# Two quantized feed-forward blocks around a gated linear-recurrence mixer

A Trainium2 kernel in raw Bass, and a series of changes to it. Each change is traced through the code, then its result is given.

The kernel keeps all of `x` on chip in `resid`, in tiles of 512 rows, and runs a feed-forward pass, a mixer pass and a second feed-forward pass over them. In a feed-forward pass GpSimd normalises a tile, TensorE turns it and runs `fc1` and `fc2` over eight groups, ScalarE applies scale, bias and Silu, and VectorE sums the scaled products in `z_acc`. Operands of the float32r products are split into a high part and a low remainder, the quantized weights only where `wide_flag` is set, and the first two groups of `fc2` run in plain float32. The mixer forms gates with Sigmoid and Tanh, scans a recurrence on VectorE and adds the result to `resid`. Each engine has its own program, and counted semaphores alone order them across engines, with `g_full`, `g_hi`, `y_sb` and the PSUM banks reused in rotation.

## The inputs

The reference program's inputs, by name, type and shape:

~~~text
L0_attn_x: float32 [8, 1024, 256]
L0_attn_Wa: float32 [256, 64]
L0_attn_ba: float32 [64]
L0_attn_Wb: float32 [256, 64]
L0_attn_bb: float32 [64]
L0_attn_Wc: float32 [256, 64]
L0_attn_bc: float32 [64]
L0_attn_Wd: float32 [256, 256]
L0_attn_bd: float32 [256]
L0_attn_Wy: float32 [64, 256]
L0_attn_by: float32 [256]
L0_ffn_ln_gamma: float32 [256]
L0_ffn_ln_beta: float32 [256]
L0_ffn_fc1_q: int32 [256, 1024]
L0_ffn_fc1_scales: float32 [2, 1024]
L0_ffn_fc1_bias: float32 [1024]
L0_ffn_fc2_q: int32 [1024, 256]
L0_ffn_fc2_scales: float32 [8, 256]
L0_ffn_fc2_bias: float32 [256]
~~~

## The kernel

This version passes the check below.

~~~python
from contextlib import ExitStack
import concourse.bass as bass
from concourse import mybir
ALU = mybir.AluOpType
ACT = mybir.ActivationFunctionType
AX = mybir.AxisListType
F32 = mybir.dt.float32
F32R = mybir.dt.float32r
I32 = mybir.dt.int32
P = 128
TILE = 512
SUB = TILE // P
LAG = 4
WIDE = 4096.0
EPS = 1e-5
ZERO_POINT = 128.0
def macaron_kernel(nc, x, wa, ba, wb, bb, wc, bc, wd, bd, wy, by, gamma, beta,
                   q1, s1, b1, q2, s2, b2, out):
    B, S, D = x.shape
    N = wa.shape[1]
    F = q1.shape[1]
    NT = B * S // TILE
    KC = D // P
    FC = F // P
    PAIRS = (NT - 4) // 2
    NATIVE = 2
    SPLIT = FC - NATIVE
    SUMS = SPLIT + 1
    BANKS = (((1, 1, 2, 1, 0, 2, 1, 0), (0, 0, 0, 2, 1, 0, 2, 1)),
             ((2, 2, 1, 2, 0, 1, 2, 0), (0, 0, 0, 1, 2, 0, 1, 2)))
    RESIDUAL_AT = (1, 2)
    STATISTICS_AT = 4
    RSQRT_AT = 6
    NORMALISE_AT = 7
    TURN_AT = (1, 3)
    TURN_OUT_AT = (1, 2, 3, 4)
    LOWER_PART_AT = (3, 5)
    TURN_BACK_AT = (5, 7)
    ADD_AT = (5, 7)
    assert KC == 2 and 2 * N == P and S == 2 * TILE and FC == 8 and NT % 2 == 0
    assert s1.shape[0] == KC and s2.shape[0] == FC
    x_view = x.rearrange("b s d -> (b s) d").rearrange("(t a p) d -> p t a d", p=P, a=SUB)
    out_view = out.rearrange("b s d -> (b s) d").rearrange("(t a p) d -> p t a d", p=P, a=SUB)
    R_S1, R_B1 = 0, KC * FC
    R_S2 = R_B1 + FC
    R_B2 = R_S2 + FC * KC
    R_GAMMA = R_B2 + KC
    R_BETA = R_GAMMA + KC
    R_AB = R_BETA + KC
    R_C = R_AB + 1
    ROWS = R_C + 1
    with ExitStack() as ctx:
        def sb(name, shape, dt=F32):
            return ctx.enter_context(nc.sbuf_tensor(name, shape, dt))
        def sem(name):
            return ctx.enter_context(nc.semaphore(name))
        resid = sb("resid", [P, NT, SUB, D])
        q1_int = sb("q1_int", [P, KC, F], I32)
        q2_int = sb("q2_int", [P, FC, D], I32)
        q1_sb = sb("q1_sb", [P, KC, F], F32R)
        q1_low = sb("q1_low", [P, KC, F], F32R)
        q2_sb = sb("q2_sb", [P, SPLIT, D], F32R)
        q2_low = sb("q2_low", [P, SPLIT, D], F32R)
        w2_full = sb("w2_full", [P, NATIVE, D])
        largest = sb("largest", [P, 4])
        wide_flag = sb("wide_flag", [1, 1], I32)
        wab_sb = sb("wab_sb", [P, KC, 2 * N])
        wd_sb = sb("wd_sb", [P, KC, D])
        wc_parts = sb("wc_parts", [P, KC, 2, N], F32R)
        wy_hi = sb("wy_hi", [P, D], F32R)
        wy_lo = sb("wy_lo", [P, D], F32R)
        bias_parts = sb("bias_parts", [N, 2, D], F32R)
        ones = sb("ones", [N, P], F32R)
        rows = sb("rows", [ROWS, P])
        cols = sb("cols", [P, ROWS])
        ident = sb("ident", [P, P])
        minus_half = sb("minus_half", [P, 2, SUB])
        stats = sb("stats", [P, SUB, 6])
        mean_var = sb("mean_var", [P, SUB, 2])
        neg_mean = sb("neg_mean", [P, SUB])
        var_terms = sb("var_terms", [P, 2, SUB])
        rstd = sb("rstd", [P, 2, SUB])
        shift = sb("shift", [P, 2, SUB])
        res_scale = sb("res_scale", [P, SUB])
        wait_holder = sb("wait_holder", [P, 1])
        silu_table = sb("silu_table", [P, 1])
        xhat = sb("xhat", [P, SUB, D])
        h_full = sb("h_full", [P, KC, TILE])
        h_hi = sb("h_hi", [P, 2, KC, TILE], F32R)
        h_lo = sb("h_lo", [P, 2, KC, TILE], F32R)
        u_sb = sb("u_sb", [P, 2, TILE])
        y_sb = sb("y_sb", [P, 4, TILE])
        g_full = sb("g_full", [P, 2, TILE])
        g_native = sb("g_native", [P, NATIVE, TILE])
        g_hi = sb("g_hi", [P, 4, TILE], F32R)
        g_lo = sb("g_lo", [P, 4, TILE], F32R)
        z_acc = sb("z_acc", [P, 2, KC, TILE])
        s2_wide = z_acc[:, 0, :, :].rearrange("p k n -> p (k n)")[:, 0:NATIVE * D].rearrange(
            "p (g d) -> p g d", g=NATIVE)
        assert FC * D == 2 * KC * TILE
        xn = q2_int[:, :, :].bitcast(F32).rearrange("p g d -> p (g d)")\
            .rearrange("p (b k n) -> p b k n", b=2, k=KC)
        xn_hi, xn_lo = h_hi, h_lo
        a_sb, b_sb, c_sb = u_sb[0:N, :, :], y_sb[0:N, 0:2, :], g_full[0:N, :, :]
        drive, state = y_sb[0:N, 2:4, :], z_acc[0:N, 0, :, :]
        scratch = q1_int[:, :, :].bitcast(F32).rearrange("p k f -> p (k f)").rearrange("p (b n) -> p b n", n=TILE)
        c_part, c_sum, cs_full = (scratch[0:N, i, :] for i in range(3))
        cs_parts = sb("cs_parts", [P, 2, TILE], F32R)
        raw = resid[:, NT - 1, :, :].rearrange("p a d -> p (a d)")
        bias_raw = raw[0:N, 0:2 * D].rearrange("p (b d) -> p b d", b=2)
        wy_raw = raw[:, 2 * D:3 * D]
        wc_raw = raw[:, 3 * D:3 * D + KC * N].rearrange("p (k n) -> p k n", k=KC)
        ps_fc1 = ctx.enter_context(nc.psum_tensor("ps_fc1", [P, 2, KC, TILE], F32))
        ps_z = ctx.enter_context(nc.psum_tensor("ps_z", [P, 3, TILE], F32))
        ps_tr = ctx.enter_context(nc.psum_tensor("ps_tr", [P, TILE], F32))
        ps_tr2 = ps_z[:, 2, :]
        back_banks = (ps_tr[:, :], ps_fc1[:, 0, 0, :])
        ps_ab = ps_z[:, 0, :]
        ps_c = ps_z[:, 1, :]
        ps_mix = ps_fc1
        x_loaded = [sem("x_loaded_even"), sem("x_loaded_odd")]
        rows_zero = sem("rows_zero")
        rows_loaded = sem("rows_loaded")
        mixer_rows_loaded = sem("mixer_rows_loaded")
        q1_loaded = sem("q1_loaded")
        q2_loaded = sem("q2_loaded")
        mixer_loaded = sem("mixer_loaded")
        ident_zero = sem("ident_zero")
        consts_ready = sem("consts_ready")
        rows_turned = sem("rows_turned")
        cols_ready = sem("cols_ready")
        q1_ready = sem("q1_ready")
        q2_ready = sem("q2_ready")
        s2_loaded = sem("s2_loaded")
        w2_int_ready = sem("w2_int_ready")
        w2_ready = sem("w2_ready")
        largest_found = sem("largest_found")
        largest_turned = sem("largest_turned")
        flag_ready = sem("flag_ready")
        wide_full = sem("wide_full")
        wide_ready = sem("wide_ready")
        raw_zero = sem("raw_zero")
        mixer_rounded = sem("mixer_rounded")
        mixer_ready = sem("mixer_ready")
        stored = sem("stored")
        stats_done = sem("stats_done")
        aggr_done = sem("aggr_done")
        terms_ready = sem("terms_ready")
        rstd_ready = sem("rstd_ready")
        shift_ready = sem("shift_ready")
        xhat_ready = sem("xhat_ready")
        resid_scaled = sem("resid_scaled")
        turned = sem("turned")
        turned_out = sem("turned_out")
        h_hi_ready = sem("h_hi_ready")
        h_ready = sem("h_ready")
        fc1_done = sem("fc1_done")
        u_ready = sem("u_ready")
        y_ready = sem("y_ready")
        g_hi_ready = sem("g_hi_ready")
        g_ready = sem("g_ready")
        fc2_done = sem("fc2_done")
        z_added = [sem(f"z{n}_added") for n in range(KC)]
        back_done = sem("back_done")
        ffn_added = sem("ffn_added")
        ab_done = sem("ab_done")
        c_done = sem("c_done")
        a_ready = sem("a_ready")
        b_ready = sem("b_ready")
        c_part_ready = sem("c_part_ready")
        c_sum_ready = sem("c_sum_ready")
        c_ready = sem("c_ready")
        drive_ready = sem("drive_ready")
        state_ready = sem("state_ready")
        cs_ready = sem("cs_ready")
        cs_hi_ready = sem("cs_hi_ready")
        cs_lo_ready = sem("cs_lo_ready")
        xn_ready = sem("xn_ready")
        mix_done = sem("mix_done")
        mix_added = sem("mix_added")
        def col(r):
            return cols[:, r:r + 1]
        def wait(eng, signal, count):
            if type(count) is not int or count > 0:
                eng.wait_ge(signal, count)
        def native(g):
            return g < NATIVE
        def added_after(g):
            return max(g - NATIVE + 2, 1)
        def split_count(ff, g):
            return SPLIT * ff + (g - NATIVE)
        def split_slot(g, par):
            return (g - NATIVE + SPLIT * par) % 4
        def slot_free(step, g):
            return 2 * step - (6 if g - 4 >= NATIVE else 2 * (FC - SPLIT) + 6)
        def bank_of(g, n, par):
            return ps_z[:, BANKS[par][n][g], :]
        def filled_before(bank, g, n, ff, par):
            here = [(j, m) for j in range(FC) for m in range(KC)]
            before = here[:here.index((g, n))] if g < FC else here
            for back, uses, p in ((0, before, par), (1, here, 1 - par)):
                for j, m in reversed(uses):
                    if BANKS[p][m][j] == bank:
                        return m, SUMS * (ff - back) + added_after(j)
        halves = (range(0, SUB // 2), range(SUB // 2, SUB))
        def over_tiles(eng, tile):
            tile(0, 0, 0, 2)
            tile(1, 1, 1, 2)
            with eng.Fori(0, PAIRS) as i:
                tile(2 * i + 2, 0, 2, 2)
                tile(2 * i + 3, 1, 2, 2)
            tile(NT - 2, 0, 2, 1)
            tile(NT - 1, 1, 2, 0)
        def each_tile(tile):
            for t in range(NT):
                tile(t, t % 2, min(t, 2), min(NT - 1 - t, 2))
        block = ctx.enter_context(nc.Block())
        @block.sync
        def _(sp):
            sp.dma_start(resid[:, 0, :, :], x_view[:, 0, :, :]).then_inc(x_loaded[0], 16)
            sp.wait_ge(rows_zero, 1)
            small = [(s1.rearrange("k (c p) -> (k c) p", p=P), R_S1, KC * FC),
                     (b1.rearrange("(c p) -> c p", p=P), R_B1, FC),
                     (s2.rearrange("g (n p) -> (g n) p", p=P), R_S2, FC * KC),
                     (b2.rearrange("(n p) -> n p", p=P), R_B2, KC),
                     (gamma.rearrange("(k p) -> k p", p=P), R_GAMMA, KC),
                     (beta.rearrange("(k p) -> k p", p=P), R_BETA, KC)]
            for src, r, n in small:
                sp.dma_start(rows[r:r + n, :], src).then_inc(rows_loaded, 16)
            sp.dma_start(s2_wide, s2[0:NATIVE, :].rearrange("(o g) d -> o g d", o=1).broadcast_to(
                [P, NATIVE, D])).then_inc(s2_loaded, 16)
            sp.dma_start(resid[:, 1, :, :], x_view[:, 1, :, :]).then_inc(x_loaded[1], 16)
            for dst, src in ((wab_sb[:, :, 0:N], wa), (wab_sb[:, :, N:2 * N], wb), (wc_raw, wc),
                             (wd_sb[:, :, :], wd)):
                sp.dma_start(dst, src.rearrange("(k p) n -> p k n", p=P)).then_inc(mixer_loaded, 16)
            sp.wait_ge(raw_zero, 1)
            for at in (0, N):
                sp.dma_start(wy_raw[at:at + N, :], wy).then_inc(mixer_loaded, 16)
            for at in (0, 32):
                for i, v in enumerate((by, bd)):
                    bias = v.rearrange("(a b n) -> a b n", a=1, b=1).broadcast_to([1, 2, D])
                    sp.dma_start(bias_raw[at + i:at + i + 1, :, :], bias).then_inc(mixer_loaded, 16)
            with sp.Fori(0, NT // 2 - 2) as i:
                for par in range(2):
                    sp.wait_ge(x_loaded[par], 16 * i + 16)
                    sp.dma_start(resid[:, 2 * i + (2 + par), :, :],
                                 x_view[:, 2 * i + (2 + par), :, :]).then_inc(x_loaded[par], 16)
            sp.wait_ge(mixer_ready, 1)
            for par in range(2):
                sp.wait_ge(x_loaded[par], 8 * NT - 16)
                sp.dma_start(resid[:, NT - 2 + par, :, :],
                             x_view[:, NT - 2 + par, :, :]).then_inc(x_loaded[par], 16)
            with sp.Fori(0, NT) as t:
                sp.wait_ge(ffn_added, 2 * t + (2 * NT + 2))
                sp.dma_start(out_view[:, t, :, :], resid[:, t, :, :]).then_inc(stored, 16)
            sp.wait_ge(stored, 16 * NT)
        @block.gpsimd
        def _(pool):
            nc.gpsimd.memset(rows[:, :], 0.0).then_inc(rows_zero, 1)
            nc.gpsimd.memset(ident[:, :], 0.0).then_inc(ident_zero, 1)
            pool.wait_ge(ident_zero, 1)
            nc.gpsimd.affine_select(out=ident[:, :], in_=ident[:, :], compare_op=ALU.not_equal, fill=1.0,
                                    base=0, pattern=[[-1, P]], channel_multiplier=1).then_inc(consts_ready, 1)
            pool.wait_ge(consts_ready, 1)
            nc.gpsimd.memset(minus_half[:, :, :], -0.5).then_inc(consts_ready, 1)
            pool.wait_ge(consts_ready, 2)
            nc.gpsimd.memset(bias_raw, 0.0).then_inc(raw_zero, 1)
            for v, r, at in ((ba, R_AB, 0), (bb, R_AB, N), (bc, R_C, N)):
                pool.dma_start(rows[r:r + 1, at:at + N],
                               v.rearrange("(a n) -> a n", a=1)).then_inc(mixer_rows_loaded, 16)
            def rsqrt(ln, twice):
                pool.wait_ge(aggr_done, ln + 1)
                wait(pool, xhat_ready, ln)
                n = 2 if twice else 1
                if twice:
                    nc.gpsimd.tensor_scalar(var_terms[:, 0, :], mean_var[:, :, 1], 1.0 + EPS, EPS * EPS,
                                            ALU.mult, ALU.add)
                    nc.gpsimd.tensor_scalar(var_terms[:, 1, :], mean_var[:, :, 1], 4.0, 4.0 * EPS,
                                            ALU.mult, ALU.add)
                else:
                    nc.gpsimd.tensor_scalar(var_terms[:, 0, :], mean_var[:, :, 1], 1.0, EPS, ALU.mult, ALU.add)
                nc.gpsimd.tensor_scalar(neg_mean[:, :], mean_var[:, :, 0], -1.0, 0.0, ALU.mult,
                                        ALU.add).then_inc(terms_ready, 1)
                pool.wait_ge(terms_ready, ln + 1)
                nc.gpsimd.tensor_tensor(rstd[:, 0:n, :], var_terms[:, 0:n, :], minus_half[:, 0:n, :],
                                        ALU.pow).then_inc(rstd_ready, 1)
                pool.wait_ge(rstd_ready, ln + 1)
                if twice:
                    nc.gpsimd.tensor_scalar(res_scale[:, :], rstd[:, 1, :], 1.0, 1.0, ALU.mult, ALU.add)
                means = neg_mean[:, :].rearrange("p (o a) -> p o a", o=1).broadcast_to([P, n, SUB])
                nc.gpsimd.tensor_tensor(shift[:, 0:n, :], rstd[:, 0:n, :], means, ALU.mult).then_inc(shift_ready, 1)
            def normalise(ln, t, blocks=range(SUB)):
                if blocks[0] == 0:
                    pool.wait_ge(shift_ready, ln + 1)
                    wait(pool, turned, 2 * ln)
                for a in blocks:
                    last = nc.gpsimd.tensor_scalar(xhat[:, a, :], resid[:, t, a, :], rstd[:, 0, a:a + 1],
                                                   shift[:, 0, a:a + 1], ALU.mult, ALU.add)
                if blocks[-1] == SUB - 1:
                    last.then_inc(xhat_ready, 1)
            def residual(ln, t, blocks=range(SUB)):
                if blocks[0] == 0:
                    pool.wait_ge(xhat_ready, ln + 1)
                for a in blocks:
                    last = nc.gpsimd.tensor_scalar(resid[:, t, a, :], resid[:, t, a, :], res_scale[:, a:a + 1],
                                                   shift[:, 1, a:a + 1], ALU.mult, ALU.add)
                if blocks[-1] == SUB - 1:
                    last.then_inc(resid_scaled, 1)
            def h_low(ln, ff, par, c):
                pool.wait_ge(h_hi_ready, 2 * ff + (c + 1))
                wait(pool, fc1_done, FC * ff - FC)
                nc.gpsimd.tensor_tensor(h_lo[:, par, c, :], h_full[:, c, :], h_hi[:, par, c, :].bitcast(F32),
                                        ALU.subtract).then_inc(h_ready, 1)
            def g_low(ff, g, par):
                if native(g):
                    return
                step, slot = FC * ff + g, split_slot(g, par)
                pool.wait_ge(g_hi_ready, step + 1)
                wait(pool, fc2_done, slot_free(step, g))
                nc.gpsimd.tensor_tensor(g_lo[:, slot, :], g_full[:, g % 2, :], g_hi[:, slot, :].bitcast(F32),
                                        ALU.subtract).then_inc(g_ready, 1)
            def xn_low(t, par, c):
                pool.wait_ge(turned_out, 2 * t + (2 * NT + c + 1))
                nc.gpsimd.tensor_tensor(xn_lo[:, par, c, :], xn[:, par, c, :], xn_hi[:, par, c, :].bitcast(F32),
                                        ALU.subtract).then_inc(xn_ready, 1)
            def cs_low(t, par):
                pool.wait_ge(cs_hi_ready, t + 1)
                if t == NT - 2:
                    pool.wait_ge(resid_scaled, NT + 1)
                elif t == NT - 1:
                    pool.wait_ge(h_ready, 2 * NT + 2)
                else:
                    pool.wait_ge(xn_ready, 2 * t + 4)
                nc.gpsimd.tensor_tensor(cs_parts[N:2 * N, par, :], cs_full, cs_parts[0:N, par, :].bitcast(F32),
                                        ALU.subtract).then_inc(cs_lo_ready, 1)
                pool.wait_ge(cs_lo_ready, t + 1)
            def feed_forward(ff0, ln0):
                def tile(t, par, before, behind):
                    ff, ln = t + ff0, t + ln0
                    for f in range(FC):
                        if f >= 1:
                            g_low(ff, f - 1, par)
                        elif before:
                            g_low(ff - 1, FC - 1, 1 - par)
                        if f in LOWER_PART_AT:
                            if behind >= 1:
                                h_low(ln + 1, ff + 1, 1 - par, LOWER_PART_AT.index(f))
                            elif ff0 == 0:
                                xn_low(0, 0, LOWER_PART_AT.index(f))
                        if behind >= 2 or ff0 == 0:
                            t2, twice = (t + 2, True) if behind >= 2 else (1 - behind, False)
                            if f == RSQRT_AT:
                                rsqrt(ln + 2, twice)
                            if f == NORMALISE_AT:
                                normalise(ln + 2, t2)
                        if behind >= 1 and f in RESIDUAL_AT:
                            residual(ln + 1, t + 1, halves[RESIDUAL_AT.index(f)])
                if ff0 == 0:
                    rsqrt(ln0, True)
                    normalise(ln0, 0)
                    residual(ln0, 0)
                    for c in range(KC):
                        h_low(ln0, ff0, 0, c)
                    rsqrt(ln0 + 1, True)
                    normalise(ln0 + 1, 1)
                    pool.wait_ge(s2_loaded, 16)
                    pool.wait_ge(w2_int_ready, 1)
                    nc.gpsimd.tensor_tensor(w2_full[:, :, :], w2_full[:, :, :], s2_wide,
                                            ALU.mult).then_inc(w2_ready, 1)
                each_tile(tile)
                g_low(ff0 + NT - 1, FC - 1, 1)
            feed_forward(0, 0)
            def mixer_tile(t, par, before, behind):
                if before:
                    cs_low(t - 1, 1 - par)
                twice = behind < 2
                rsqrt(t + (NT + 2), twice)
                for c in range(KC):
                    if behind:
                        xn_low(t + 1, 1 - par, c)
                    else:
                        h_low(2 * NT, NT, 0, c)
                if behind == 1:
                    residual(t + (NT + 2), 0)
            each_tile(mixer_tile)
            cs_low(NT - 1, 1)
            feed_forward(NT, 2 * NT)
        @block.scalar
        def _(act):
            act.dma_start(q1_int[:, :, :], q1.rearrange("(k p) f -> p k f", p=P)).then_inc(q1_loaded, 16)
            act.dma_start(q2_int[:, :, :], q2.rearrange("(g p) d -> p g d", p=P)).then_inc(q2_loaded, 16)
            act.wait_ge(consts_ready, 2)
            nc.scalar.activation(silu_table[:, :], minus_half[:, 0, 0:1], ACT.Silu)
            act.wait_ge(q1_loaded, 16)
            nc.scalar.activation(q1_sb[:, :, :], q1_int[:, :, :], ACT.Copy, bias=-ZERO_POINT).then_inc(q1_ready, 1)
            act.wait_ge(rows_turned, 1)
            nc.scalar.activation(cols[:, :], ps_tr2[:, 0:ROWS], ACT.Copy).then_inc(cols_ready, 1)
            act.wait_ge(q2_loaded, 16)
            nc.scalar.activation(q2_sb[:, :, :], q2_int[:, NATIVE:FC, :], ACT.Copy,
                                 bias=-ZERO_POINT).then_inc(q2_ready, 1)
            act.wait_ge(cols_ready, 1)
            def affine(ln, ff, par, c, outs=(0, 1), bank=ps_tr):
                if 0 in outs:
                    act.wait_ge(turned, 2 * ln + (c + 1))
                    wait(act, h_ready, 2 * ff + (c - 1))
                    nc.scalar.activation(h_full[:, c, :], bank[:, :], ACT.Identity, bias=col(R_BETA + c),
                                         scale=col(R_GAMMA + c)).then_inc(turned_out, 1)
                if 1 in outs:
                    act.wait_ge(turned_out, 2 * ln + (c + 1))
                    wait(act, fc1_done, FC * ff - FC)
                    nc.scalar.activation(h_hi[:, par, c, :], h_full[:, c, :], ACT.Copy).then_inc(h_hi_ready, 1)
            def first_group(step, f):
                act.wait_ge(fc1_done, step + 1)
                wait(act, y_ready, step - 1)
                nc.scalar.activation(u_sb[:, f % 2, :], ps_fc1[:, f % 2, 0, :], ACT.Identity,
                                     bias=col(R_B1 + f), scale=col(R_S1 + f)).then_inc(u_ready, 1)
            def first_sum(ff, par):
                for n in range(KC):
                    act.wait_ge(fc2_done, 2 * (FC * ff + (NATIVE - 1)) + (n + 1))
                    wait(act, back_done, 2 * ff - 2)
                    nc.scalar.activation(z_acc[:, par, n, :], bank_of(NATIVE - 1, n, par), ACT.Identity,
                                         bias=col(R_B2 + n)).then_inc(z_added[n], 1)
            def silu(ff, g, par):
                step = FC * ff + g
                act.wait_ge(y_ready, step + 1)
                if native(g):
                    wait(act, fc2_done, 2 * step - 14)
                    nc.scalar.activation(g_native[:, g, :], y_sb[:, g % 4, :], ACT.Silu).then_inc(g_hi_ready, 1)
                    return
                wait(act, g_ready, split_count(ff, g) - 1)
                nc.scalar.activation(g_full[:, g % 2, :], y_sb[:, g % 4, :], ACT.Silu)
                wait(act, fc2_done, slot_free(step, g))
                nc.scalar.activation(g_hi[:, split_slot(g, par), :], y_sb[:, g % 4, :],
                                     ACT.Silu).then_inc(g_hi_ready, 1)
            def turn_out(t, par, c, outs=(0, 1), bank=ps_tr):
                if 0 in outs:
                    act.wait_ge(turned, 2 * t + (2 * NT + c + 1))
                    nc.scalar.activation(xn[:, par, c, :], bank[:, :], ACT.Copy)
                if 1 in outs:
                    if type(t) is int and t < 2:
                        act.wait_ge(fc1_done, FC * (NT - 1 + t))
                    nc.scalar.activation(xn_hi[:, par, c, :], bank[:, :], ACT.Copy).then_inc(turned_out, 1)
            def feed_forward(ff0, ln0):
                def tile(t, par, before, behind):
                    ff, ln = t + ff0, t + ln0
                    for f in range(FC):
                        first_group(FC * ff + f, f)
                        if f >= 1:
                            silu(ff, f - 1, par)
                        elif before:
                            silu(ff - 1, FC - 1, 1 - par)
                        if f in TURN_OUT_AT:
                            c, rounded = divmod(TURN_OUT_AT.index(f), 2)
                            if behind:
                                affine(ln + 1, ff + 1, 1 - par, c, (rounded,))
                            elif ff0 == 0:
                                turn_out(0, 0, c, (rounded,))
                        if f - LAG == NATIVE - 1:
                            first_sum(ff, par)
                if ff0 == 0:
                    for c in range(KC):
                        affine(ln0, ff0, 0, c, bank=(ps_tr, ps_tr2)[c])
                    nc.scalar.activation(w2_full[:, :, :], q2_int[:, 0:NATIVE, :], ACT.Copy,
                                         bias=-ZERO_POINT).then_inc(w2_int_ready, 1)
                over_tiles(act, tile)
                silu(ff0 + NT - 1, FC - 1, 1)
            feed_forward(0, 0)
            def mixer_tile(t, par, before, behind):
                act.wait_ge(ab_done, t + 1)
                nc.scalar.activation(a_sb[:, par, :], ps_ab[0:N, :], ACT.Sigmoid,
                                     bias=cols[0:N, R_AB:R_AB + 1]).then_inc(a_ready, 1)
                nc.scalar.activation(b_sb[:, par, :], ps_ab[N:2 * N, :], ACT.Identity,
                                     bias=cols[N:2 * N, R_AB:R_AB + 1]).then_inc(b_ready, 1)
                act.wait_ge(c_done, t + 1)
                nc.scalar.activation(c_part, ps_c[N:2 * N, :], ACT.Identity,
                                     bias=cols[N:2 * N, R_C:R_C + 1]).then_inc(c_part_ready, 1)
                for c in range(KC) if before else ():
                    if behind:
                        turn_out(t + 1, 1 - par, c, bank=(ps_tr, ps_tr2)[c])
                    else:
                        affine(2 * NT, NT, 0, c, bank=(ps_tr, ps_tr2)[c])
                act.wait_ge(c_sum_ready, t + 1)
                nc.scalar.activation(c_sb[:, par, :], c_sum, ACT.Tanh).then_inc(c_ready, 1)
                normalise(t + (NT + 2), 1 - behind if behind < 2 else t + 2)
                if not behind:
                    nc.scalar.activation(silu_table[:, :], minus_half[:, 0, 0:1], ACT.Silu)
                act.wait_ge(cs_ready, t + 1)
                wait(act, mix_done, 2 * t - 2)
                nc.scalar.activation(cs_parts[0:N, par, :], cs_full, ACT.Copy).then_inc(cs_hi_ready, 1)
            def normalise(ln, t):
                act.wait_ge(shift_ready, ln + 1)
                act.wait_ge(turned, 2 * ln)
                for a in range(SUB):
                    last = nc.scalar.activation(xhat[:, a, :], resid[:, t, a, :], ACT.Identity,
                                                bias=shift[:, 0, a:a + 1], scale=rstd[:, 0, a:a + 1])
                last.then_inc(xhat_ready, 1)
            for c in range(KC):
                turn_out(1, 1, c)
            over_tiles(act, mixer_tile)
            feed_forward(NT, 2 * NT)
        @block.vector
        def _(dve):
            def statistics(t):
                for a in range(SUB):
                    last = nc.vector.bn_stats(stats[:, a, :], resid[:, t, a, :])
                last.then_inc(stats_done, 1)
            def variance(ln):
                dve.wait_ge(stats_done, ln + 1)
                wait(dve, terms_ready, ln)
                nc.vector.memset(wait_holder[:, :], 0.0)
                for a in range(SUB):
                    last = nc.vector.bn_aggr(mean_var[:, a, :], stats[:, a, :])
                last.then_inc(aggr_done, 1)
            def second_group(step, f):
                dve.wait_ge(u_ready, step + 1)
                wait(dve, g_hi_ready, step - 3)
                nc.vector.scalar_tensor_tensor(out=y_sb[:, f % 4, :], in0=ps_fc1[:, f % 2, 1, :],
                                               scalar=col(R_S1 + FC + f), in1=u_sb[:, f % 2, :],
                                               op0=ALU.mult, op1=ALU.add).then_inc(y_ready, 1)
            def add_group(ff, g, par, parts=range(KC)):
                for n in parts if not native(g) else ():
                    dve.wait_ge(fc2_done, 2 * (FC * ff + g) + (n + 1))
                    dve.wait_ge(z_added[n], SUMS * ff + (added_after(g) - 1))
                    z = z_acc[:, par, n, :]
                    nc.vector.scalar_tensor_tensor(out=z, in0=bank_of(g, n, par), scalar=col(R_S2 + KC * g + n),
                                                   in1=z, op0=ALU.mult, op1=ALU.add).then_inc(z_added[n], 1)
            def add_ffn(ff, t, half, bank=back_banks[0]):
                dve.wait_ge(back_done, 2 * ff + (half + 1))
                dve.wait_ge(resid_scaled, ff + 1)
                part = resid[:, t, 2 * half:2 * half + 2, :]
                nc.vector.scalar_tensor_tensor(out=part, in0=bank.rearrange("p (a d) -> p a d", a=2),
                                               scalar=0.25, in1=part, op0=ALU.mult,
                                               op1=ALU.add).then_inc(ffn_added, 1)
            def feed_forward(ff0, ln0):
                def tile(t, par, before, behind):
                    ff, ln = t + ff0, t + ln0
                    for f in range(FC):
                        here = f >= LAG
                        group = (ff if here else ff - 1, (f - LAG) % FC, par if here else 1 - par)
                        if before or here:
                            add_group(*group, range(1))
                        second_group(FC * ff + f, f)
                        if before or here:
                            add_group(*group, range(1, KC))
                        if ff0 and not before and f == 0:
                            for half in range(2):
                                add_mixer(NT - 1, 1, half)
                        if ff0 == 0 and not before and f == 3:
                            prepare_mixer()
                        if (behind >= 2 or ff0 == 0) and f == STATISTICS_AT:
                            if behind >= 2 and ff0 == 0:
                                dve.wait_ge(x_loaded[par], 8 * t + (32 if par == 0 else 24))
                            statistics(t + 2 if behind >= 2 else 1 - behind)
                            variance(ln + 2)
                        if before and f in ADD_AT:
                            add_ffn(ff - 1, t - 1, ADD_AT.index(f))
                if ff0 == 0:
                    dve.wait_ge(x_loaded[0], 16)
                    statistics(0)
                    variance(ln0)
                    largest_of(0, q1_sb, q1_ready, 1)
                    largest_of(1, q2_sb, q2_ready, 1)
                    find_width()
                    dve.wait_ge(x_loaded[1], 16)
                    statistics(1)
                    variance(ln0 + 1)
                over_tiles(dve, tile)
                end = ff0 + NT
                if ff0 == 0:
                    statistics(2)
                    variance(NT + 2)
                for f in range(LAG):
                    add_group(end - 1, FC + f - LAG, 1)
                for half in range(2):
                    add_ffn(end - 1, NT - 1, half, back_banks[half if ff0 else 0])
            def prepare_mixer():
                nc.vector.tensor_scalar(ones[:, :], ident[0:N, :], 0.0, 1.0, ALU.mult, ALU.add)
                dve.wait_ge(mixer_loaded, 16 * 10)
                nc.vector.tensor_copy(wc_parts[:, :, 0, :], wc_raw)
                nc.vector.tensor_copy(wy_hi[:, :], wy_raw)
                nc.vector.tensor_copy(bias_parts[:, :, :], bias_raw).then_inc(mixer_rounded, 1)
                dve.wait_ge(mixer_rounded, 1)
                nc.vector.tensor_tensor(wc_parts[:, :, 1, :], wc_raw, wc_parts[:, :, 0, :].bitcast(F32),
                                        ALU.subtract)
                nc.vector.tensor_tensor(wy_lo[:, :], wy_raw, wy_hi[:, :].bitcast(F32), ALU.subtract)
                nc.vector.tensor_tensor(bias_parts[32:34, :, :], bias_raw[32:34, :, :],
                                        bias_parts[32:34, :, :].bitcast(F32),
                                        ALU.subtract).then_inc(mixer_ready, 1)
            def add_mixer(t, par, half):
                dve.wait_ge(mix_done, 2 * t + (half + 1))
                part = resid[:, t, 2 * half:2 * half + 2, :]
                nc.vector.tensor_tensor(part, ps_mix[:, par, half, :].rearrange("p (a d) -> p a d", a=2), part,
                                        ALU.add).then_inc(mix_added, 1)
            def largest_of(i, q, ready, count):
                dve.wait_ge(ready, count)
                nc.vector.tensor_reduce(out=largest[:, i:i + 1], in_=q[:, :, :].bitcast(F32), axis=AX.XY,
                                        op=ALU.max, apply_absolute_value=True).then_inc(largest_found, 1)
            def find_width():
                dve.wait_ge(largest_found, 2)
                nc.vector.tensor_reduce(out=largest[:, 2:3], in_=largest[:, 0:2], axis=AX.X,
                                        op=ALU.max).then_inc(largest_found, 1)
                dve.wait_ge(largest_turned, 1)
                nc.vector.tensor_reduce(out=largest[0:1, 3:4], in_=ps_z[0:1, 0, 0:P], axis=AX.X,
                                        op=ALU.max).then_inc(largest_found, 1)
                dve.wait_ge(largest_found, 4)
                nc.vector.tensor_scalar(wide_flag[:, :], largest[0:1, 3:4], WIDE, None,
                                        ALU.is_ge).then_inc(flag_ready, 1)
                dve.wait_ge(flag_ready, 1)
                wide = dve.value_load(wide_flag[0:1, 0:1], min_val=0, max_val=1)
                with dve.If(wide > 0):
                    chunks = [(q1_low[:, k, :], q1_sb[:, k, :], q1_int[:, k, :]) for k in range(KC)]
                    chunks += [(q2_low[:, :, :], q2_sb[:, :, :], q2_int[:, NATIVE:FC, :])]
                    for i, (low, high, whole) in enumerate(chunks):
                        nc.vector.tensor_scalar(whole.bitcast(F32), whole, -ZERO_POINT, None,
                                                ALU.add).then_inc(wide_full, 1)
                        dve.wait_ge(wide_full, i + 1)
                        nc.vector.tensor_tensor(low, whole.bitcast(F32), high.bitcast(F32),
                                                ALU.subtract).then_inc(wide_ready, 1)
            feed_forward(0, 0)
            def scan(t, par):
                dve.wait_ge(b_ready, t + 1)
                nc.vector.scalar_tensor_tensor(out=drive[:, par, :], in0=a_sb[:, par, :], scalar=1.0,
                                               in1=b_sb[:, par, :], op0=ALU.subtract,
                                               op1=ALU.mult).then_inc(drive_ready, 1)
                dve.wait_ge(drive_ready, t + 1)
                nc.vector.tensor_tensor_scan(state[:, par, :], a_sb[:, par, :], drive[:, par, :],
                                             state[:, 0, TILE - 1:TILE] if par else 0.0,
                                             ALU.mult, ALU.subtract).then_inc(state_ready, 1)
            def mixer_tile(t, par, before, behind):
                twice = behind < 2
                t2 = 1 - behind if twice else t + 2
                if before:
                    statistics(t2)
                    variance(t + (NT + 2))
                scan(t, par)
                dve.wait_ge(c_part_ready, t + 1)
                nc.vector.tensor_tensor(c_sum, ps_c[0:N, :], c_part, ALU.add).then_inc(c_sum_ready, 1)
                if before:
                    for half in range(2):
                        add_mixer(t - 1, 1 - par, half)
                dve.wait_ge(state_ready, t + 1)
                dve.wait_ge(c_ready, t + 1)
                wait(dve, cs_lo_ready, t)
                nc.vector.tensor_tensor(cs_full, c_sb[:, par, :], state[:, par, :], ALU.mult).then_inc(cs_ready, 1)
            over_tiles(dve, mixer_tile)
            feed_forward(NT, 2 * NT)
        @block.tensor
        def _(pe):
            pe.wait_ge(consts_ready, 1)
            pe.wait_ge(rows_loaded, 16 * 6)
            pe.wait_ge(mixer_rows_loaded, 16 * 3)
            nc.tensor.transpose(ps_tr2[:, 0:ROWS], rows[:, :], ident[0:ROWS, 0:ROWS]).then_inc(rows_turned, 1)
            def turn(ln, c, bank=ps_tr, banks=1):
                pe.wait_ge(xhat_ready, ln + 1)
                wait(pe, turned_out, 2 * ln + (c - banks + 1))
                for a in range(SUB):
                    last = nc.tensor.transpose(bank[:, a * P:(a + 1) * P], xhat[:, a, c * P:(c + 1) * P],
                                               ident[:, :])
                last.then_inc(turned, 1)
            def products(out, pairs, start=True, stop=True):
                for i, (w, v) in enumerate(pairs):
                    last = nc.tensor.matmul(out, w, v, start=start and i == 0, stop=stop and i == len(pairs) - 1)
                return last
            def fc1(step, ff, f, par):
                if f == 0:
                    pe.wait_ge(h_ready, 2 * ff + 2)
                wait(pe, y_ready, step - 1)
                for k in range(KC):
                    last = products(ps_fc1[:, f % 2, k, :],
                                    [(w[:, k, f * P:(f + 1) * P], h[:, par, k, :])
                                     for w in q1_parts for h in (h_hi, h_lo)])
                last.then_inc(fc1_done, 1)
            def fc2(ff, g, par):
                if native(g):
                    if type(ff) is int and ff == 0 and g == 0:
                        pe.wait_ge(w2_ready, 1)
                    pe.wait_ge(g_hi_ready, FC * ff + (g + 1))
                else:
                    pe.wait_ge(g_ready, split_count(ff, g) + 1)
                for n in range(KC):
                    if g == 0 or not native(g):
                        chunk, count = filled_before(BANKS[par][n][g], g, n, ff, par)
                        wait(pe, z_added[chunk], count)
                    at = slice(n * P, (n + 1) * P)
                    if native(g):
                        last = nc.tensor.matmul(bank_of(g, n, par), w2_full[:, g, at], g_native[:, g, :],
                                                start=g == 0, stop=g == NATIVE - 1)
                    else:
                        last = products(bank_of(g, n, par), [(w[:, g - NATIVE, at], v[:, split_slot(g, par), :])
                                                             for w in q2_parts for v in (g_hi, g_lo)])
                    last.then_inc(fc2_done, 1)
            def turn_back(ff, par, half, turns, bank=back_banks[0]):
                for n in range(KC):
                    pe.wait_ge(z_added[n], SUMS * ff + SUMS)
                pe.wait_ge(turned_out, turns)
                wait(pe, ffn_added, 2 * ff + (half if bank is back_banks[0] else 0))
                for a in range(2):
                    at = (2 * half + a) * P
                    for n in range(KC):
                        last = nc.tensor.transpose(bank[:, a * D + n * P:a * D + (n + 1) * P],
                                                   z_acc[:, par, n, at:at + P], ident[:, :])
                last.then_inc(back_done, 1)
            def feed_forward(ff0, ln0):
                def tile(t, par, before, behind):
                    ff, ln = t + ff0, t + ln0
                    for f in range(FC):
                        fc1(FC * ff + f, ff, f, par)
                        if f >= LAG:
                            fc2(ff, f - LAG, par)
                        elif before:
                            fc2(ff - 1, FC + f - LAG, 1 - par)
                        if (behind or ff0 == 0) and f in TURN_AT:
                            if f == TURN_AT[0]:
                                wait(pe, ffn_added, 2 * ff - 2)
                            turn(ln + 1, TURN_AT.index(f))
                        if ff0 and not before and f == 0:
                            y_products(NT - 1, 1)
                            pe.wait_ge(mix_added, 2 * NT)
                        if before and f in TURN_BACK_AT:
                            turn_back(ff - 1, 1 - par, TURN_BACK_AT.index(f),
                                      2 * ln + (4 if behind or ff0 == 0 else 2))
                over_tiles(pe, tile)
                end = ff0 + NT
                for f in range(LAG):
                    fc2(end - 1, FC + f - LAG, 1)
                    if ff0 == 0 and f < 2:
                        if f == 0:
                            pe.wait_ge(mixer_ready, 1)
                            pe.wait_ge(turned_out, 2 * NT + 2)
                            pe.wait_ge(y_ready, FC * NT - 1)
                        d_products(0, 0, f)
                        if f == 0:
                            pe.wait_ge(ffn_added, 2 * NT - 2)
                        turn(NT + 1, f)
                if ff0:
                    for half in range(2):
                        turn_back(end - 1, 1, half, 6 * NT, back_banks[half])
            def d_products(t, par, half):
                nc.tensor.matmul(ps_mix[:, par, half, :], ones[:, :],
                                 bias_parts[:, :, :].rearrange("p b d -> p (b d)"), start=True, stop=False,
                                 skip_group_check=True)
                for a in range(2):
                    at = (2 * half + a) * P
                    for k in range(KC):
                        nc.tensor.matmul(ps_mix[:, par, half, a * D:(a + 1) * D], xn[:, par, k, at:at + P],
                                         wd_sb[:, k, :], start=False, stop=False, skip_group_check=True)
            def y_products(t, par):
                pe.wait_ge(cs_lo_ready, t + 1)
                for a in range(SUB):
                    for w in (wy_hi, wy_lo):
                        mm = nc.tensor.matmul(ps_mix[:, par, a // 2, (a % 2) * D:(a % 2 + 1) * D],
                                              cs_parts[:, par, a * P:(a + 1) * P], w[:, :], start=False,
                                              stop=a % 2 == 1 and w is wy_lo, skip_group_check=True)
                    if a % 2:
                        mm.then_inc(mix_done, 1)
            def wait_bank(bank):
                chunk, count = filled_before(bank, FC, 0, NT - 1, 1)
                pe.wait_ge(z_added[chunk], count)
            def mixer_tile(t, par, before, behind):
                pe.wait_ge(turned_out, 2 * t + (2 * NT + 2))
                if before:
                    pe.wait_ge(b_ready, t)
                else:
                    wait_bank(0)
                products(ps_ab, [(wab_sb[:, k, :], xn[:, par, k, :]) for k in range(KC)]).then_inc(ab_done, 1)
                if not before:
                    turn_back(NT - 1, 1, 0, 2 * NT + 4)
                pe.wait_ge(xn_ready, 2 * t + 2)
                if before:
                    pe.wait_ge(c_sum_ready, t)
                else:
                    wait_bank(1)
                products(ps_c, [(wc_parts[:, k, :, :].rearrange("p b n -> p (b n)"), v[:, par, k, :])
                                for k in range(KC) for v in (xn_hi, xn_lo)]).then_inc(c_done, 1)
                if not before:
                    turn_back(NT - 1, 1, 1, 2 * NT + 4)
                    return
                if before == 1:
                    pe.wait_ge(ffn_added, 2 * NT)
                turn(t + (NT + 1), 0, ps_tr, before)
                turn(t + (NT + 1), 1, ps_tr2, 2)
                if before == 2:
                    y_products(t - 1, 1 - par)
                wait(pe, mix_added, 2 * t - 2)
                for half in range(2):
                    d_products(t, par, half)
                if before == 1:
                    y_products(t - 1, 1 - par)
            def program():
                feed_forward(0, 0)
                over_tiles(pe, mixer_tile)
                pe.wait_ge(mix_added, 2 * NT - 2)
                feed_forward(NT, 2 * NT)
            pe.wait_ge(cols_ready, 1)
            for c in range(KC):
                turn(0, c, (ps_tr, ps_tr2)[c], 2)
            pe.wait_ge(largest_found, 3)
            nc.tensor.transpose(ps_z[0:1, 0, 0:P], largest[:, 2:3], ident[:, :]).then_inc(largest_turned, 1)
            pe.wait_ge(cols_ready, 1)
            pe.wait_ge(flag_ready, 1)
            wide = pe.value_load(wide_flag[0:1, 0:1], min_val=0, max_val=1)
            with pe.If(wide < 1):
                q1_parts, q2_parts = (q1_sb,), (q2_sb,)
                program()
            with pe.Else():
                q1_parts, q2_parts = (q1_sb, q1_low), (q2_sb, q2_low)
                pe.wait_ge(wide_ready, KC + 1)
                program()
_INS = ['L0_attn_x', 'L0_attn_Wa', 'L0_attn_ba', 'L0_attn_Wb', 'L0_attn_bb', 'L0_attn_Wc', 'L0_attn_bc',
        'L0_attn_Wd', 'L0_attn_bd', 'L0_attn_Wy', 'L0_attn_by', 'L0_ffn_ln_gamma', 'L0_ffn_ln_beta',
        'L0_ffn_fc1_q', 'L0_ffn_fc1_scales', 'L0_ffn_fc1_bias', 'L0_ffn_fc2_q', 'L0_ffn_fc2_scales',
        'L0_ffn_fc2_bias']
def kernel(**inputs):
    import numpy as _np
    import concourse.bacc as _bacc
    from concourse import mybir as _mybir
    from concourse.bass_utils import run_bass_kernel_spmd as _run
    nc = _bacc.Bacc("TRN2", target_bir_lowering=False, num_devices=1)
    arrays, args = {}, []
    for name in _INS:
        a = _np.ascontiguousarray(inputs[name])
        arrays[f"in_{name}"] = a
        args.append(nc.dram_tensor(f"in_{name}", a.shape, _mybir.dt.from_np(a.dtype), kind="ExternalInput").ap())
    shape = inputs['L0_attn_x'].shape
    out = nc.dram_tensor("out_x", shape, _mybir.dt.float32, kind="ExternalOutput").ap()
    macaron_kernel(nc, *args, out)
    r = _run(nc, [arrays], core_ids=[0])
    return r.results[0]["out_x"]
~~~

## The check

Each version is built for the chip and then run in the instruction-level simulator with its race detector on. The run must end, and the outputs must be finite and agree with the reference within bounds. A version can fail by a data race (a PSUM bank conflict among them), a semaphore race, a deadlock, NaN or inf, wrong values, a read of memory that it has not written, or a refusal by the build. The simulator fills memory that was never written with NaN and refuses most reads of bytes that still belong to an earlier tile.

## Change 1, to the kernel above

~~~diff
--- before.py
+++ after.py
@@ -90,7 +90,7 @@
         h_lo = sb("h_lo", [P, 2, KC, TILE], F32R)
         u_sb = sb("u_sb", [P, 2, TILE])
         y_sb = sb("y_sb", [P, 4, TILE])
-        g_full = sb("g_full", [P, 2, TILE])
+        g_full = sb("g_full", [P, 4, TILE])
         g_native = sb("g_native", [P, NATIVE, TILE])
         g_hi = sb("g_hi", [P, 4, TILE], F32R)
         g_lo = sb("g_lo", [P, 4, TILE], F32R)
@@ -101,7 +101,7 @@
         xn = q2_int[:, :, :].bitcast(F32).rearrange("p g d -> p (g d)")\
             .rearrange("p (b k n) -> p b k n", b=2, k=KC)
         xn_hi, xn_lo = h_hi, h_lo
-        a_sb, b_sb, c_sb = u_sb[0:N, :, :], y_sb[0:N, 0:2, :], g_full[0:N, :, :]
+        a_sb, b_sb, c_sb = u_sb[0:N, :, :], y_sb[0:N, 0:2, :], g_full[0:N, 0:2, :]
         drive, state = y_sb[0:N, 2:4, :], z_acc[0:N, 0, :, :]
         scratch = q1_int[:, :, :].bitcast(F32).rearrange("p k f -> p (k f)").rearrange("p (b n) -> p b n", n=TILE)
         c_part, c_sum, cs_full = (scratch[0:N, i, :] for i in range(3))
@@ -317,7 +317,7 @@
                 step, slot = FC * ff + g, split_slot(g, par)
                 pool.wait_ge(g_hi_ready, step + 1)
                 wait(pool, fc2_done, slot_free(step, g))
-                nc.gpsimd.tensor_tensor(g_lo[:, slot, :], g_full[:, g % 2, :], g_hi[:, slot, :].bitcast(F32),
+                nc.gpsimd.tensor_tensor(g_lo[:, slot, :], g_full[:, slot, :], g_hi[:, slot, :].bitcast(F32),
                                         ALU.subtract).then_inc(g_ready, 1)
             def xn_low(t, par, c):
                 pool.wait_ge(turned_out, 2 * t + (2 * NT + c + 1))
@@ -418,20 +418,22 @@
                 for n in range(KC):
                     act.wait_ge(fc2_done, 2 * (FC * ff + (NATIVE - 1)) + (n + 1))
                     wait(act, back_done, 2 * ff - 2)
+                    wait(act, z_added[n], SUMS * ff)
                     nc.scalar.activation(z_acc[:, par, n, :], bank_of(NATIVE - 1, n, par), ACT.Identity,
                                          bias=col(R_B2 + n)).then_inc(z_added[n], 1)
-            def silu(ff, g, par):
+            def silu_pair(ff, g, par):
                 step = FC * ff + g
-                act.wait_ge(y_ready, step + 1)
+                both = slice(g % 4, g % 4 + 2)
+                act.wait_ge(y_ready, step + 2)
                 if native(g):
-                    wait(act, fc2_done, 2 * step - 14)
-                    nc.scalar.activation(g_native[:, g, :], y_sb[:, g % 4, :], ACT.Silu).then_inc(g_hi_ready, 1)
+                    wait(act, fc2_done, 2 * step - 2 * FC + 4)
+                    nc.scalar.activation(g_native[:, g:g + 2, :], y_sb[:, both, :], ACT.Silu).then_inc(g_hi_ready, 2)
                     return
-                wait(act, g_ready, split_count(ff, g) - 1)
-                nc.scalar.activation(g_full[:, g % 2, :], y_sb[:, g % 4, :], ACT.Silu)
-                wait(act, fc2_done, slot_free(step, g))
-                nc.scalar.activation(g_hi[:, split_slot(g, par), :], y_sb[:, g % 4, :],
-                                     ACT.Silu).then_inc(g_hi_ready, 1)
+                slot = split_slot(g, par)
+                wait(act, g_ready, split_count(ff, g) - 2)
+                nc.scalar.activation(g_full[:, slot:slot + 2, :], y_sb[:, both, :], ACT.Silu)
+                wait(act, fc2_done, slot_free(step, g) + 2)
+                nc.scalar.activation(g_hi[:, slot:slot + 2, :], y_sb[:, both, :], ACT.Silu).then_inc(g_hi_ready, 2)
             def turn_out(t, par, c, outs=(0, 1), bank=ps_tr):
                 if 0 in outs:
                     act.wait_ge(turned, 2 * t + (2 * NT + c + 1))
@@ -445,10 +447,10 @@
                     ff, ln = t + ff0, t + ln0
                     for f in range(FC):
                         first_group(FC * ff + f, f)
-                        if f >= 1:
-                            silu(ff, f - 1, par)
-                        elif before:
-                            silu(ff - 1, FC - 1, 1 - par)
+                        if f % 2 == 0 and f:
+                            silu_pair(ff, f - 2, par)
+                        elif f == 0 and before:
+                            silu_pair(ff - 1, FC - 2, 1 - par)
                         if f in TURN_OUT_AT:
                             c, rounded = divmod(TURN_OUT_AT.index(f), 2)
                             if behind:
@@ -463,7 +465,7 @@
                     nc.scalar.activation(w2_full[:, :, :], q2_int[:, 0:NATIVE, :], ACT.Copy,
                                          bias=-ZERO_POINT).then_inc(w2_int_ready, 1)
                 over_tiles(act, tile)
-                silu(ff0 + NT - 1, FC - 1, 1)
+                silu_pair(ff0 + NT - 1, FC - 2, 1)
             feed_forward(0, 0)
             def mixer_tile(t, par, before, behind):
                 act.wait_ge(ab_done, t + 1)
~~~

Silu now runs over two groups at once in `silu_pair`, `g_full` grows to four slots indexed by `slot`, and `first_sum` gains a wait on `z_added[n]`. Two things are to be checked: whether the `g_ready` and `fc2_done` waits in `silu_pair` cover both slots each activation overwrites, and whether the `y_ready` and `g_hi_ready` waits between `silu_pair` and `second_group` can always be met.

A split pair starting at `split_count(ff, g)` = s has `slot` 0 or 2, so it writes slots 0:2 or 2:4. The groups last held there are s − 4 and s − 3. `g_low` raises `g_ready` once per group, so `split_count(ff, g) - 2` means both were read. In `g_hi`, the second slot's old group lies one step later, two `fc2_done` increments, which `slot_free(step, g) + 2` adds. The native wait, 2·step − 12, is the count after step − 7, the previous tile's group 1. Both slots are covered each time.

`second_group` waits for `g_hi_ready` at step − 3. With increments of 2, an even step needs the pair ending at step − 3, an odd one the pair ending at step − 4. `silu_pair` needs `y_ready` at step + 2; the `add_group` ahead of that later `second_group` handles step − 3, again an earlier pair. `g_low` of group 6 waits for ScalarE's next `f == 0`, whose `fc1` needs `h_ready`, already raised at `f` 3 and 5. `first_sum`, at `f == 5`, needs SUMS·ff, which group 7's sum reaches at VectorE's `f == 3`. No circle forms.

Verdict: it passes the check.

Result: the version passed the check.

## Change 2, on top of change 1

~~~diff
--- before.py
+++ after.py
@@ -107,7 +107,7 @@
         c_part, c_sum, cs_full = (scratch[0:N, i, :] for i in range(3))
         cs_parts = sb("cs_parts", [P, 2, TILE], F32R)
         raw = resid[:, NT - 1, :, :].rearrange("p a d -> p (a d)")
-        bias_raw = raw[0:N, 0:2 * D].rearrange("p (b d) -> p b d", b=2)
+        bias_raw = raw[:, 0:2 * D].rearrange("p (b d) -> p b d", b=2)
         wy_raw = raw[:, 2 * D:3 * D]
         wc_raw = raw[:, 3 * D:3 * D + KC * N].rearrange("p (k n) -> p k n", k=KC)
         ps_fc1 = ctx.enter_context(nc.psum_tensor("ps_fc1", [P, 2, KC, TILE], F32))
@@ -204,16 +204,16 @@
                         return m, SUMS * (ff - back) + added_after(j)
         halves = (range(0, SUB // 2), range(SUB // 2, SUB))
         def over_tiles(eng, tile):
-            tile(0, 0, 0, 2)
-            tile(1, 1, 1, 2)
+            tile(0, 0, 0, 3)
+            tile(1, 1, 1, 3)
             with eng.Fori(0, PAIRS) as i:
-                tile(2 * i + 2, 0, 2, 2)
-                tile(2 * i + 3, 1, 2, 2)
-            tile(NT - 2, 0, 2, 1)
-            tile(NT - 1, 1, 2, 0)
+                tile(2 * i + 2, 0, 2, 3)
+                tile(2 * i + 3, 1, 2, 3)
+            for behind in (3, 2, 1, 0):
+                tile(NT - 1 - behind, 1 - behind % 2, 2, behind)
         def each_tile(tile):
             for t in range(NT):
-                tile(t, t % 2, min(t, 2), min(NT - 1 - t, 2))
+                tile(t, t % 2, min(t, 2), min(NT - 1 - t, 3))
         block = ctx.enter_context(nc.Block())
         @block.sync
         def _(sp):
~~~

`bias_raw` now spans all partitions of `raw`, and `over_tiles` and `each_tile` pass `behind` values up to 3, with four tiles written out after the `Fori`. Two things are to be checked: whether `PAIRS` and the four trailing calls make `over_tiles` visit each tile exactly once, and whether `bias_raw` and `bias_parts` have matching shapes in the `tensor_copy` of `prepare_mixer`.

`PAIRS` is still `(NT - 4) // 2`. The first two calls take tiles 0 and 1, the `Fori` takes tiles 2 to NT − 3, and the trailing loop takes NT − 4 to NT − 1. That makes NT + 2 calls: ScalarE, VectorE and TensorE visit NT − 4 and NT − 3 twice, while `each_tile` gives them to GpSimd once. The engines' semaphore counts no longer agree, a fault that can act only when the kernel runs.

`bias_parts` is `[N, 2, D]` with N = 64, and `bias_raw` is now `raw[:, 0:2 * D]`, 128 partitions. VectorE's `feed_forward(0, 0)` reaches `prepare_mixer` at `f == 3` of the first call, `tile(0, 0, 0, 3)`. There `nc.vector.tensor_copy(bias_parts[:, :, :], bias_raw)` pairs 64 partitions with 128. The Trainium skill's page "SBUF — State Buffer" states that an instruction has one count of active channels for its operands, so no instruction can express this copy. The build refuses it while emitting the first tile, before any doubled tile could run.

Verdict: the build refuses it.

Result: the version was refused by the build.

~~~text
AssertionError: tensor_copy partition size mismatch: AP[0] has 64 partitions, AP[1] has 128 partitions
  line 569, in feed_forward: over_tiles(dve, tile)
  line 207, in over_tiles: tile(0, 0, 0, 3)
  line 551, in tile: prepare_mixer()
  line 583, in prepare_mixer: nc.vector.tensor_copy(bias_parts[:, :, :], bias_raw).then_inc(mixer_rounded, 1)
~~~

## Change 3, to the kernel above

~~~diff
--- before.py
+++ after.py
@@ -107,7 +107,7 @@
         c_part, c_sum, cs_full = (scratch[0:N, i, :] for i in range(3))
         cs_parts = sb("cs_parts", [P, 2, TILE], F32R)
         raw = resid[:, NT - 1, :, :].rearrange("p a d -> p (a d)")
-        bias_raw = raw[0:N, 0:2 * D].rearrange("p (b d) -> p b d", b=2)
+        bias_raw = raw[:, 0:2 * D].rearrange("p (b d) -> p b d", b=2)
         wy_raw = raw[:, 2 * D:3 * D]
         wc_raw = raw[:, 3 * D:3 * D + KC * N].rearrange("p (k n) -> p k n", k=KC)
         ps_fc1 = ctx.enter_context(nc.psum_tensor("ps_fc1", [P, 2, KC, TILE], F32))
~~~

The view `bias_raw` now covers all partitions of `raw` where it covered the first `N`. Two things are to be checked: whether the larger `memset` of `bias_raw` stays clear of the bytes that `wy_raw` and `wc_raw` receive, and whether every instruction in `prepare_mixer` that pairs `bias_raw` with `bias_parts` has operands of equal shape.

`raw` has SUB · D = 1024 columns in each partition. `bias_raw` takes columns 0 to 511, `wy_raw` 512 to 767 and `wc_raw` 768 to 895. `nc.gpsimd.memset(bias_raw, 0.0)` now covers 64 more partitions but the same columns, so it writes no byte that the loads of `wy_raw` or `wc_raw` fill. The bias rows go to partitions 0, 1, 32 and 33 only after `raw_zero`. This place holds.

In `prepare_mixer`, `bias_raw` meets `bias_parts` twice. The closing subtraction slices both to `[32:34, :, :]`, two partitions each. The earlier `nc.vector.tensor_copy(bias_parts[:, :, :], bias_raw)` slices neither: its output is `[N, 2, D]`, 64 partitions, and its input is 128 partitions of 2 × 256. The Trainium skill's page "SBUF — State Buffer" says that an operand takes its partitions from dim 0 and that the instruction carries one channel count, so 64 and 128 cannot share this `tensor_copy`. VectorE's first tile calls `prepare_mixer` at `f == 3` with `ff0 == 0`, and the build refuses the copy there.

Verdict: the build refuses it.

Result: the version was refused by the build.

~~~text
AssertionError: tensor_copy partition size mismatch: AP[0] has 64 partitions, AP[1] has 128 partitions
  line 567, in feed_forward: over_tiles(dve, tile)
  line 207, in over_tiles: tile(0, 0, 0, 2)
  line 549, in tile: prepare_mixer()
  line 581, in prepare_mixer: nc.vector.tensor_copy(bias_parts[:, :, :], bias_raw).then_inc(mixer_rounded, 1)
~~~
